# A change to a kernel

A Trainium2 kernel in raw Bass. Each change is traced through the code before it is run; then its result is given, and at the end why.

## The inputs

From the reference program:

~~~python
kernel_name = 'mk_flamingo_gated_d2_seqx_r4_8e3410'
~~~

The reference program's inputs, by name, type and shape:

~~~text
x: float32 [16, 100, 256]
ctx_1024: float32 [16, 361, 256]
g_xattn: float32 [2]
g_ffn: float32 [2]
L0_xattn_wq: float32 [256, 256]
L0_xattn_bq: float32 [256]
L0_xattn_wk: float32 [256, 256]
L0_xattn_bk: float32 [256]
L0_xattn_wv: float32 [256, 256]
L0_xattn_bv: float32 [256]
L0_xattn_wo: float32 [256, 256]
L0_xattn_bo: float32 [256]
L0_xattn_w1: float32 [256, 1024]
L0_xattn_b1: float32 [1024]
L0_xattn_w2: float32 [1024, 256]
L0_xattn_b2: float32 [256]
L0_xattn_g1: float32 [256]
L0_xattn_be1: float32 [256]
L0_xattn_g2: float32 [256]
L0_xattn_be2: float32 [256]
L0_ffn_gate_w: float32 [256, 8]
L0_ffn_gate_b: float32 [8]
L0_ffn_w1: float32 [8, 256, 512]
L0_ffn_b1: float32 [8, 512]
L0_ffn_w2: float32 [8, 256, 512]
L0_ffn_b2: float32 [8, 512]
L0_ffn_wg: float32 [8, 512, 512]
L0_ffn_bg: float32 [8, 512]
L0_ffn_w3: float32 [8, 512, 256]
L0_ffn_b3: float32 [8, 256]
L1_xattn_Wq_w: float32 [256, 256]
L1_xattn_Wq_b: float32 [256]
L1_xattn_Wk_w: float32 [256, 256]
L1_xattn_Wk_b: float32 [256]
L1_xattn_Wv_w: float32 [256, 256]
L1_xattn_Wv_b: float32 [256]
L1_xattn_Wo_w: float32 [256, 256]
L1_xattn_Wo_b: float32 [256]
L1_ffn_norm_scale: float32 [256]
L1_ffn_wg: float32 [256, 16]
L1_ffn_bg: float32 [16]
L1_ffn_w1: float32 [16, 256, 512]
L1_ffn_b1: float32 [16, 512]
L1_ffn_w2: float32 [16, 256, 256]
L1_ffn_b2: float32 [16, 256]
~~~

## The kernel

This version passes the check below. Parts that the changes do not touch are left out, as marked.

~~~python
from contextlib import ExitStack
import concourse.bass as bass
from concourse import mybir
ALU = mybir.AluOpType
ACT = mybir.ActivationFunctionType
F32 = mybir.dt.float32
BF16 = mybir.dt.bfloat16
I32 = mybir.dt.int32
U32 = mybir.dt.uint32
AX = mybir.AxisListType
P = 128
NT, TQ, D = 16, 100, 256
# ... lines 13 to 16 left out
KD = D // P
DFF = 1024
FD = DFF // P
QUAD = 4
NQ = NT // QUAD
N4 = QUAD * TQ
NTOK = NT * TQ
PADK = 3 * KMAX
EPS = 1e-5
E0, TOP0, F0 = 8, 2, 512
E1, TOP1, F1 = 16, 4, 256
NB0 = (NTOK * TOP0 + E0 * (P - 1)) // P
NB1 = (NTOK * TOP1 + E1 * (P - 1)) // P
W0 = 2 * (KD * F0) + 4 * F0 + 4 * D
W1 = KD * 2 * F1 + 2 * D
CNT = NTOK // P + 1
C_ID, C_TRI, C_ONE, C_MASK, C_PE, C_HALF, C_PART = 0, 128, 256, 384, 392, 393, 394
C_THR, C_IOTA, C_REV0, C_REV1 = 395, 395 + CNT, 395 + CNT + P, 395 + CNT + P + E0
C_N = C_REV1 + 16
A_U, A_UT = 36864, 30720
# ... lines 37 to 41 left out
A_XN = E1 * W1
# ... lines 43 to 48 left out
        self.eng, self.sem, self.base, self.n = eng, sem, 0, 0
# ... lines 50 to 55 left out
def build(nc, a, out):
    with ExitStack() as ctx:
# ... lines 58 to 60 left out
        def sem(name):
            if name not in sems:
                sems[name] = ctx.enter_context(nc.semaphore(name))
            return sems[name]
        PS = ctx.enter_context(nc.psum_tensor("PS", [P, 8, 512], F32))
        AR = sb("arena", [P, E0 * W0])
        X = sb("X", [P, NT, D])
        CST = sb("consts", [P, C_N])
# ... lines 69 to 72 left out
        WORK = sb("work", [P, 4096])
        ST6 = sb("bn_stats", [P, NT, 6])
        MV = sb("mean_var", [P, NT, 2])
        RS = sb("rstd", [P, NT])
# ... lines 77 to 82 left out
        SMH = sb("head_sum", [P, 3, TQ])
        GW = sb("gate_w", [P, KD, 16 + 8])
        GB = sb("gate_b", [P, 16 + 8])
        GATE = sb("gates", [P, 4, NT])
        EBI = sb("block_expert", [P, NB1], I32)
        TOK = sb("token_of_row", [P, NB1], U32)
        PAIR = sb("pair_of_row", [P, NB1], U32)
        OHB = sb("block_onehot", [P, NB1], BF16)
        OHX = sb("onehot_rows", [P, 4, P], BF16)
        XS = [nc.dram_tensor(f"tokens{l}", (NTOK, D), F32, kind="Internal").ap() for l in range(2)]
        YS = [nc.dram_tensor(f"pairs_y{l}", (NTOK * top + nb * P, D), F32, kind="Internal").ap()
              for l, (top, nb) in enumerate([(TOP0, NB0), (TOP1, NB1)])]
        IDN = CST[:, C_ID:C_ID + P]
# ... lines 96 to 107 left out
        U = ar(A_U, NT, D)
# ... lines 109 to 122 left out
        XN = ar(A_XN, NT, D)
        NSC = ar(A_NS, D)
        ATV = [AT[:, i, :].rearrange("p (k t) -> p k t", k=KD) for i in range(2)]
        def wk(off, n):
            return WORK[:, off:off + n]
        PB = [wk(2 * PADK * i, 2 * PADK).rearrange("p (j k) -> p j k", j=2) for i in range(4)]
        def results(l, t, n=1):
            top = TOP0 if l == 0 else TOP1
            v = wk((t % 8) * top * D, n * top * D) if l == 0 else ar(A_XN + t * top * D, n * top * D)
            return v.rearrange("p (k d) -> p k d", d=D)
        def pair_codes(l, top, nb):
            n = top * NT
            if l == 0:
                o = (wk(0, n * P // 2), wk(n * P // 2, n * nb), wk(n * P // 2 + n * nb, n * nb // 2))
            else:
                o = (AR[:, A_U:A_U + n * P // 2], AR[:, A_UT:A_UT + n * nb], AR[:, A_XN:A_XN + n * nb // 2])
            pr, pb, eq = (v.bitcast(BF16) for v in o)
            return (pr.rearrange("p (n r) -> p n r", r=P), pb.rearrange("p (n c b) -> p n c b", c=2, b=nb),
                    eq.rearrange("p (n b) -> p n b", b=nb))
        block = ctx.enter_context(nc.Block())
        @block.sync
        def _(sp):
            def load(dst, src, name):
                sp.dma_start(dst, src).then_inc(sem(name), 16)
            def wload(dst, src, name, k):
                load(dst, src.rearrange("(k p) n -> p k n", k=k), name)
# ... lines 149 to 160 left out
            for q in range(NQ):
                t = slice(q * QUAD, (q + 1) * QUAD)
                load(X[0:TQ, t, :], a["x"][t].rearrange("b p d -> p b d"), f"in_x{q}")
            load(CST[:], a["consts"], "in_const")
            load(COLS[:], a["cols"], "in_cols")
            load(TG[:], a["gates"].partition_broadcast(P), "in_gates")
            for i, n in enumerate(["wq", "wk", "wv", "wo"]):
# ... lines 168 to 180 left out
            def tokens_out(l, src, ready, per_quad):
                rows = XS[l].rearrange("(t p) d -> p t d", p=TQ)
                for q in range(NQ):
                    sp.wait_ge(sem(ready), per_quad(q))
                    load(rows[:, q * QUAD:(q + 1) * QUAD, :], src[0:TQ, q * QUAD:(q + 1) * QUAD, :], f"tokens_out{l}")
            def attn_ctx(l):
                with sp.Fori(0, (NT - 2) // 2) as r:
                    for h in range(2):
                        sp.wait_ge(sem(f"v_done{l}"), 6 * r + 3 * (h + 1))
                        ctx_tile(2 * r + h + 2, h, f"in_ct{h}" + ("" if l == 0 else "b"))
            attn_ctx(0)
            sp.wait_ge(sem("bias_zeroed"), 1)
# ... lines 193 to 198 left out
            tokens_out(0, U, "ln_out", lambda q: 2 * NQ + 2 * (q + 1))
            sp.wait_ge(sem("ff_added"), NT)
            expert0(PRE0, "in_e0")
            sp.wait_ge(sem("ln_out"), 4 * NQ)
            for e in range(PRE0 + 1, E0 - 2):
                expert0(e, "in_e0")
            sp.wait_ge(sem("logit_done0"), 1)
            expert0(E0 - 2, "in_e0")
            sp.wait_ge(sem("tokens_out0"), 16 * NQ)
            expert0(E0 - 1, "in_e0")
            def results_back(l, top, nb):
                for par in range(2):
                    n = len([i for i in range(nb) if i % 2 == par])
                    sp.wait_ge(sem(f"y_out{l}_{par}"), 16 * n)
                rows = YS[l][0:NTOK * top].rearrange("(u p) d -> p u d", p=TQ)
# ... lines 214 to 220 stand in the diff
                wload([WQ, WK, WV, WO][i], a["L1_xattn_" + n], "in_w4b", KD)
            load(BC[0], a["L1_xattn_Wv_b"].partition_broadcast(P), "in_w4b")
            load(BC[1], a["L1_xattn_Wo_b"].partition_broadcast(P), "in_w4b")
            ctx_tile(0, 0, "in_ct0b")
            results_back(0, TOP0, NB0)
            ctx_tile(1, 1, "in_ct1b")
            for e in range(PRE1):
                expert1(e, "in_e1")
            attn_ctx(1)
            sp.wait_ge(sem("wo_added1"), NT + 1)
            load(NSC, a["L1_ffn_norm_scale"].partition_broadcast(P), "in_nsc")
            for e in range(PRE1, E1):
                expert1(e, "in_e1")
            tokens_out(1, XN, "xn_out", lambda q: QUAD * (q + 1))
            results_back(1, TOP1, NB1)
            for q in range(NQ):
                sp.wait_ge(sem("y_used1"), TOP1 * QUAD * (q + 1))
                t = slice(q * QUAD, (q + 1) * QUAD)
                load(out[t].rearrange("b p d -> p b d"), X[0:TQ, t, :], "out_done")
            sp.wait_ge(sem("out_done"), 16 * NQ)
        @block.gpsimd
        def _(pool):
# ... lines 243 to 246 left out
            def rstd(n, t0=0, nt=NT):
                pool.wait_ge(sem("ln_var"), n)
                r = RS[0:TQ, t0:t0 + nt]
                nc.gpsimd.tensor_tensor(r, r, CST[0:TQ, C_HALF:C_HALF + 1].to_broadcast([TQ, nt]),
                                        ALU.pow).then_inc(sem("ln_rstd"), 1)
            def blockdiag(l, b, par, wait):
                if wait:
                    pool.wait_ge(sem(f"s_done{l}"), (8 if l == 0 else 3) * (b - 1))
                for c in range(KD):
                    q = QT[:, c, bass.ds(b * TQ, TQ)].rearrange("p (a t) -> p a t", a=1)
                    m = CST[:, C_MASK:C_MASK + 8].unsqueeze(2)
                    nc.gpsimd.tensor_tensor(QB[par][:, c], q.to_broadcast([P, 8, TQ]),
                                            m.to_broadcast([P, 8, TQ]), ALU.mult).then_inc(sem(f"qb_done{l}"), 1)
            def blocks_io(l, nb):
                lag = 2 if l == 0 else 3
                def fetch(i):
                    nc.gpsimd.indirect_dma_start(
                        out=wk((i % 2) * D, D), out_offset=None, in_=XS[l],
                        in_offset=bass.IndirectOffsetOnAxis(ap=TOK[:, i:i + 1], axis=0),
                    ).then_inc(sem(f"in_blk{l}_{i % 2}"), 16)
                def store(i):
                    pool.wait_ge(sem(f"y_ready{l}"), i + 1)
                    nc.gpsimd.indirect_dma_start(
                        out=YS[l], out_offset=bass.IndirectOffsetOnAxis(ap=PAIR[:, i:i + 1], axis=0),
                        in_=wk(3584 + (i % 2) * D, D), in_offset=None,
                    ).then_inc(sem(f"y_out{l}_{i % 2}"), 16)
                pool.wait_ge(sem(f"rows_known{l}"), 1)
# ... lines 274 to 279 stand in the diff
                    if i >= lag:
# ... lines 281 to 286 stand in the diff
                blockdiag(l, 1, 1, False)
                pool.wait_ge(sem(f"q_evac{l}"), 2 * NQ)
            rstd(1)
            first_blockdiags(0)
            with pool.Fori(0, (NT - 2) // 2) as r:
                for h in range(2):
                    blockdiag(0, 2 * r + h + 2, h, True)
            rstd(2)
            pool.wait_ge(sem("wo_added0"), NT)
            nc.gpsimd.memset(WORK[0:96, 0:2048 + 2 * F1 + D], 0.0).then_inc(sem("bias_zeroed"), 1)
# ... lines 297 to 302 stand in the diff
            for q in range(NQ):
                rstd(11 + q, q * QUAD, QUAD)
            def head_weights(b, par, wait, more):
                for ch, (k0, kn) in enumerate(KCH):
                    pool.wait_ge(sem("rcp_done1"), 3 * b + ch + 1)
                    e = EH[ch][0:kn].rearrange("p a (h t) -> p (a h) t", h=QUAD)
                    r = SMH[0:kn, ch, :].rearrange("p (a t) -> p a t", a=1)
                    nc.gpsimd.tensor_tensor(e, e, r.to_broadcast([kn, H, TQ]), ALU.mult).then_inc(sem("p_done1"), 1)
                    if ch == 1 and more:
                        blockdiag(1, b + 2, par, wait)
            first_blockdiags(1)
            with pool.Fori(0, (NT - 2) // 2) as r:
                for h in range(2):
                    head_weights(2 * r + h, h, True, True)
# ... lines 317 to 323 stand in the diff
            act.wait_ge(sem("in_gates"), 16)
            nc.scalar.activation(TG[:], TG[:], ACT.Tanh).then_inc(sem("tg_ready"), 1)
            act.wait_ge(sem("in_cols"), 16)
            def t_evac(n, g, c, bank):
                act.wait_ge(sem("tr_done"), 2 * NQ * n + KD * g + c + 1)
                nc.scalar.activation(UT[:, c, g * N4:(g + 1) * N4], PS[:, bank, 0:N4],
                                     ACT.Identity).then_inc(sem("tr_evac"), 1)
            def transposes(n):
                for g in range(NQ):
                    for c in range(KD):
                        t_evac(n, g, c, (KD * g + c) % 4)
            def k_evac(l, b, par, m, bank=None):
                act.wait_ge(sem(f"k_done{l}"), 2 * b + m + 1)
                nc.scalar.activation(KT[par][:, m, :], PS[:, bank or (7 if l == 0 else 6 + m), 0:NK], ACT.Identity,
                                     bias=COLS[:, (2 if l == 0 else 14) + m:(3 if l == 0 else 15) + m]
                                     ).then_inc(sem(f"k_evac{l}"), 1)
            def o_evac(l, b, par):
                per = 8 if l == 0 else 3
                act.wait_ge(sem(f"pv_done{l}"), per * (b + 1))
                src = PS[:, 6, 0:KD * TQ] if l == 0 else PS[:, 4:6, 0:TQ]
                dst = AT[:, par, :] if l == 0 else ATV[par]
                nc.scalar.activation(dst, src, ACT.Identity).then_inc(sem(f"o_evac{l}"), 1)
# ... lines 346 to 416 left out
            def gate_exp(l, top):
                act.wait_ge(sem(f"top_ready{l}"), 1)
                nc.scalar.activation(GATE[0:TQ, 0:top], GATE[0:TQ, 0:top], ACT.Exp).then_inc(sem(f"gate_exp{l}"), 1)
            gate_exp(0, TOP0)
            def partition_code(l, top, nb):
                act.wait_ge(sem(f"block_code{l}"), 1)
                _, pb, eq = pair_codes(l, top, nb)
                nc.scalar.activation(pb[0:TQ, :, 0, :], eq[0:TQ], ACT.Identity,
                                     scale=CST[0:TQ, C_PART:C_PART + 1]).then_inc(sem(f"part_code{l}"), 1)
            partition_code(0, TOP0, NB0)
            za, zt, s = wk(1024, 512), wk(2048, 512), wk(2560, 512)
            def xt_evac(l, i, par):
                act.wait_ge(sem(f"xt_done{l}"), i + 1)
                nc.scalar.activation(wk(512 + par * D, D), PS[:, 4, 0:D], ACT.Identity).then_inc(sem(f"xt_evac{l}"), 1)
            def y_evac(l, i, par, wait):
                act.wait_ge(sem(f"y_done{l}"), i + 1)
                if wait is not None:
                    act.wait_ge(sem(f"y_out{l}_{par}"), wait)
                nc.scalar.activation(wk(3584 + par * D, D), PS[:, 3, 0:D], ACT.Identity).then_inc(sem(f"y_ready{l}"), 1)
            def blocks0(i, par, first, last, yw):
                act.wait_ge(sem("a_done"), i + 1)
                nc.scalar.activation(za, PS[:, 0, :], ACT.Identity).then_inc(sem("a_copied"), 1)
                if not first:
                    act.wait_ge(sem("st_done"), i)
                    nc.scalar.activation(wk(3072, 512), PS[:, 6, :], ACT.Identity).then_inc(sem("st_evac"), 1)
# ... lines 442 to 453 left out
            R0 = (NB0 - 4) // 2
# ... lines 455 to 457 left out
            for i in range(2 * R0 + 3, NB0):
                blocks0(i, i % 2, False, i == NB0 - 1, 16 * ((i - 1) // 2))
            act.wait_ge(sem("st_done"), NB0)
            nc.scalar.activation(wk(3072, 512), PS[:, 6, :], ACT.Identity).then_inc(sem("st_evac"), 1)
            y_evac(0, NB0 - 1, (NB0 - 1) % 2, 16 * ((NB0 - 1) // 2))
# ... lines 463 to 484 left out
            gate_exp(1, TOP1)
            partition_code(1, TOP1, NB1)
            def blocks1(i, par, xt, st, yw):
# ... lines 488 to 490 left out
                nc.scalar.activation(wk(1280, D), wk(1024, D), ACT.Sigmoid, scale=1.702).then_inc(sem("sig_ready"), 1)
                if yw is not None:
                    y_evac(1, i - 2, par, yw)
                if st:
                    act.wait_ge(sem("st_done1"), i)
                    nc.scalar.activation(wk(3072, D), PS[:, 6, 0:D], ACT.Identity).then_inc(sem("st_evac1"), 1)
# ... lines 497 to 501 left out
            R1 = (NB1 - 5) // 2
# ... lines 503 to 505 left out
            for i in range(2 * R1 + 4, NB1):
                blocks1(i, i % 2, i + 1 < NB1, True, 16 * ((i - 2) // 2))
            y_evac(1, NB1 - 2, NB1 % 2, 16 * ((NB1 - 2) // 2))
            act.wait_ge(sem("st_done1"), NB1)
            nc.scalar.activation(wk(3072, D), PS[:, 6, 0:D], ACT.Identity).then_inc(sem("st_evac1"), 1)
            y_evac(1, NB1 - 1, (NB1 - 1) % 2, 16 * ((NB1 - 1) // 2))
        @block.vector
        def _(dve):
            link = Chain(dve, sem("v_chain"))
            dve.wait_ge(sem("in_const"), 16)
            def stats(t, src):
                nc.vector.bn_stats(ST6[0:TQ, t, :], src[0:TQ, t, :]).then_inc(sem("bn_done"), 1)
            def variance(t0, nt):
                st = ST6[0:TQ, t0:t0 + nt]
                me, mo, m2e, m2o = (st[:, :, c] for c in (1, 4, 2, 5))
                mean, dif, rs = MV[0:TQ, t0:t0 + nt, 0], MV[0:TQ, t0:t0 + nt, 1], RS[0:TQ, t0:t0 + nt]
                link(nc.vector.tensor_tensor(mean, me, mo, ALU.add))
                link(nc.vector.tensor_scalar(mean, mean, 0.5, None, ALU.mult))
                link(nc.vector.tensor_tensor(dif, me, mo, ALU.subtract))
                link(nc.vector.scalar_tensor_tensor(out=dif, in0=dif, scalar=0.25, in1=dif, op0=ALU.mult, op1=ALU.mult))
                link(nc.vector.tensor_tensor(rs, m2e, m2o, ALU.add))
                link(nc.vector.scalar_tensor_tensor(out=dif, in0=rs, scalar=1.0 / D, in1=dif, op0=ALU.mult, op1=ALU.add))
                nc.vector.tensor_scalar(rs, dif, EPS, None, ALU.add).then_inc(sem("ln_var"), 1)
            def apply(q, src, gamma=None, beta=None):
                for t in range(q * QUAD, (q + 1) * QUAD):
                    ins = nc.vector.tensor_scalar(U[0:TQ, t, :], src[0:TQ, t, :], MV[0:TQ, t, 0:1],
                                                  RS[0:TQ, t:t + 1], ALU.subtract, ALU.mult)
                if gamma is not None:
                    link(ins)
                    v = U[0:TQ, q * QUAD:(q + 1) * QUAD, :]
                    link(nc.vector.tensor_tensor(v, v, gamma[0:TQ].unsqueeze(1).to_broadcast([TQ, QUAD, D]), ALU.mult))
                    ins = nc.vector.tensor_tensor(v, v, beta[0:TQ].unsqueeze(1).to_broadcast([TQ, QUAD, D]), ALU.add)
                ins.then_inc(sem("ln_out"), 1)
            def norm(bn, rstd, src, gamma=None, beta=None):
                dve.wait_ge(sem("bn_done"), bn)
                variance(0, NT)
                dve.wait_ge(sem("ln_rstd"), rstd)
                for q in range(NQ):
                    apply(q, src, gamma, beta)
# ... lines 545 to 553 left out
            for t in range(NT):
                if t % QUAD == 0:
                    dve.wait_ge(sem(f"in_x{t // QUAD}"), 16)
                stats(t, X)
            dve.wait_ge(sem("bn_done"), NT)
            variance(0, NT)
            dve.wait_ge(sem("ln_rstd"), 1)
            apply(0, X)
# ... lines 562 to 565 left out
            for q in range(1, NQ):
                apply(q, X)
            ch0 = Chain(dve, sem("attn_chain0"))
            def p_norm(b, g, ch):
                dve.wait_ge(sem("exp_done"), 8 * b + g + 1)
                ch(nc.vector.reciprocal(RCP[0:TQ, g % 4, :], SUM[0:TQ, g % 4, :]))
                for j in range(2):
                    v = PB[g % 4][0:TQ, j, 0:NK]
                    ins = nc.vector.tensor_scalar(v, v, RCP[0:TQ, g % 4, j:j + 1], None, ALU.mult)
                ins.then_inc(sem("p_done"), 1)
            def wo_add0(b, par):
# ... lines 577 to 580 left out
                u = U[0:TQ, b, :]
                nc.vector.tensor_tensor(u, u, TMP[0:TQ, par, :], ALU.add).then_inc(sem("wo_added0"), 1)
                dve.wait_ge(sem("wo_added0"), b + 1)
                stats(b, U)
            def attn0(b, par, first, last, ch):
                for g in range(8):
                    n = 8 * b + g
                    dve.wait_ge(sem("s_done0"), n + 1)
                    nc.vector.tensor_reduce(NMX[0:TQ, 2 * g:2 * g + 2], PS[0:TQ, 2 * (g % 2):2 * (g % 2) + 2, 0:NK],
                                            axis=AX.X, op=ALU.max, negate=True).then_inc(sem("mx_done"), 1)
# ... lines 591 to 608 left out
            norm(2 * NT, 2, U, BC[2], BC[3])
# ... lines 610 to 617 left out
            for br, o, n in ((BR0, 0, 3 * F0 + D), (BR1, 2048, 2 * F1 + D)):
                three_parts(br[0:96], wk(o, n)[0:96])
            dve.wait_ge(sem("tg_ready"), 1)
            for q in range(NQ):
                for t in range(q * QUAD, (q + 1) * QUAD):
# ... lines 623 to 626 left out
                    u = U[0:TQ, t, :]
                    nc.vector.tensor_tensor(u, u, TMP[0:TQ, t % 2, :], ALU.add).then_inc(sem("ff_added"), 1)
                    dve.wait_ge(sem("ff_added"), t + 1)
                    stats(t, U)
                dve.wait_ge(sem("bn_done"), 2 * NT + 2 * QUAD * q + QUAD)
                variance(q * QUAD, QUAD)
                dve.wait_ge(sem("ln_rstd"), 3 + 2 * q)
                apply(q, U, BC[5], BC[6])
                dve.wait_ge(sem("ln_out"), 2 * NQ + 2 * q + 1)
                x, u = (v[0:TQ, q * QUAD:(q + 1) * QUAD, :] for v in (X, U))
                link(nc.vector.scalar_tensor_tensor(out=x, in0=u, scalar=TG[0:TQ, 0:1], in1=x, op0=ALU.mult, op1=ALU.add))
                for t in range(q * QUAD, (q + 1) * QUAD):
                    stats(t, X)
                dve.wait_ge(sem("bn_done"), 2 * NT + 2 * QUAD * (q + 1))
                variance(q * QUAD, QUAD)
                dve.wait_ge(sem("ln_rstd"), 4 + 2 * q)
                apply(q, X)
            dve.wait_ge(sem("ln_out"), 4 * NQ)
            def route(l, top, E, nb, stride, logit_ps):
                NE = NT * E
                c0 = 0 if l == 0 else E0
                L, SC, M, A, B, C, POS = (wk(o * 256, NE) for o in range(7))
                OH = [wk((7 + k) * 256, NE) for k in range(top)]
                v3 = lambda t, n=TQ: t[0:n].rearrange("p (t e) -> p t e", e=E)
                dve.wait_ge(sem("in_gw"), 16 * 4)
                dve.wait_ge(sem(f"logit_done{l}"), 1)
                link(nc.vector.tensor_tensor(v3(L), v3(logit_ps), GB[0:TQ, c0:c0 + E].unsqueeze(1).to_broadcast([TQ, NT, E]), ALU.add))
                rev = CST[0:TQ, (C_REV0 if l == 0 else C_REV1):(C_REV0 if l == 0 else C_REV1) + E].unsqueeze(1).to_broadcast([TQ, NT, E])
                for k in range(top):
                    link(nc.vector.tensor_reduce(GATE[0:TQ, k, :], v3(L), axis=AX.X, op=ALU.max))
                    link(nc.vector.tensor_tensor(v3(SC), v3(L), GATE[0:TQ, k, :].unsqueeze(2).to_broadcast([TQ, NT, E]), ALU.is_equal))
                    link(nc.vector.tensor_tensor(v3(SC), v3(SC), rev, ALU.mult))
                    link(nc.vector.tensor_reduce(RS[0:TQ], v3(SC), axis=AX.X, op=ALU.max))
                    link(nc.vector.tensor_tensor(v3(OH[k]), v3(SC), RS[0:TQ].unsqueeze(2).to_broadcast([TQ, NT, E]), ALU.is_equal))
                    if k + 1 < top:
                        link(nc.vector.scalar_tensor_tensor(out=L[0:TQ], in0=OH[k][0:TQ], scalar=-3.0e38, in1=L[0:TQ],
                                                            op0=ALU.mult, op1=ALU.add))
                    if k:
                        src = OH[0] if k == 1 else M
                        ins = nc.vector.tensor_tensor(M[0:TQ], src[0:TQ], OH[k][0:TQ], ALU.add)
                        if k == top - 1:
# ... lines 668 to 671 left out
                link(nc.vector.tensor_copy(RS[0:TQ], GATE[0:TQ, 0, :]))
                nc.vector.tensor_tensor(GATE[0:TQ, 0:top], GATE[0:TQ, 0:top], RS[0:TQ].unsqueeze(1).to_broadcast([TQ, top, NT]),
                                        ALU.subtract).then_inc(sem(f"top_ready{l}"), 1)
                dve.wait_ge(sem(f"gate_exp{l}"), 1)
                link(nc.vector.tensor_reduce(RS[0:TQ], GATE[0:TQ, 0:top].rearrange("p k t -> p t k"), axis=AX.X, op=ALU.add))
                link(nc.vector.reciprocal(RS[0:TQ], RS[0:TQ]))
                link(nc.vector.tensor_scalar(RS[0:TQ], RS[0:TQ], TG[0:TQ, 2 + l:3 + l], None, ALU.mult))
                link(nc.vector.tensor_tensor(GATE[0:TQ, 0:top], GATE[0:TQ, 0:top], RS[0:TQ].unsqueeze(1).to_broadcast([TQ, top, NT]), ALU.mult))
                dve.wait_ge(sem(f"rank_done{l}"), 1)
                link(nc.vector.tensor_copy(C, PS[:, 1, 0:NE]))
                src, dst = C, A
                s = 1
                while s < NT:
                    link(nc.vector.tensor_tensor(dst[:, s * E:NE], src[:, s * E:NE], src[:, 0:NE - s * E], ALU.add))
                    link(nc.vector.tensor_copy(dst[:, 0:s * E], src[:, 0:s * E]))
                    src, dst = dst, (B if dst is A else A)
                    s *= 2
                cnt = src[:, NE - E:NE]
                link(nc.vector.tensor_tensor(POS, src, C, ALU.subtract))
                link(nc.vector.tensor_tensor(POS[0:TQ], POS[0:TQ], PS[0:TQ, 0, 0:NE], ALU.add))
                big = wk(11 * 256, 1040)
                cmp = big[:, 0:E * CNT].rearrange("p (e c) -> p e c", c=CNT)
                link(nc.vector.tensor_tensor(cmp, cnt.unsqueeze(2).to_broadcast([P, E, CNT]),
                                             CST[:, C_THR:C_THR + CNT].unsqueeze(1).to_broadcast([P, E, CNT]), ALU.is_gt))
                NBK, S1, S2 = (SC[:, o * E:(o + 1) * E] for o in range(3))
                link(nc.vector.tensor_reduce(NBK, cmp, axis=AX.X, op=ALU.add))
                src, dst, s = NBK, S1, 1
                while s < E:
                    link(nc.vector.tensor_tensor(dst[:, s:E], src[:, s:E], src[:, 0:E - s], ALU.add))
                    link(nc.vector.tensor_copy(dst[:, 0:s], src[:, 0:s]))
                    src, dst = dst, (S2 if dst is S1 else S1)
                    s *= 2
                link(nc.vector.tensor_tensor(dst, src, NBK, ALU.subtract))
                link(nc.vector.tensor_scalar(dst, dst, float(P), None, ALU.mult))
                link(nc.vector.tensor_tensor(v3(POS), v3(POS), dst[0:TQ].unsqueeze(1).to_broadcast([TQ, NT, E]), ALU.add))
                NP = top * NT
                slot, blk, pos = (wk(3872 + o * 64, NP)[0:TQ] for o in range(3))
# ... lines 709 to 723 stand in the diff
                link(nc.vector.scalar_tensor_tensor(out=pos, in0=blk, scalar=-float(P), in1=slot, op0=ALU.mult, op1=ALU.add))
                if l:
                    dve.wait_ge(sem("tokens_out1"), 16 * NQ)
                pr, pb, eq = pair_codes(l, top, nb)
                nc.vector.tensor_tensor(eq[0:TQ], blk.unsqueeze(2).to_broadcast([TQ, NP, nb]),
                                        CST[0:TQ, C_IOTA:C_IOTA + nb].unsqueeze(1).to_broadcast([TQ, NP, nb]),
                                        ALU.is_equal).then_inc(sem(f"block_code{l}"), 1)
# ... lines 731 to 743 stand in the diff
                link(nc.vector.tensor_scalar(t, t, ROUND, None, ALU.add))
# ... lines 745 to 751 stand in the diff
                link(nc.vector.scalar_tensor_tensor(out=u, in0=u, scalar=float(TQ), in1=p1, op0=ALU.mult, op1=ALU.add))
                link(nc.vector.tensor_scalar(p1, p1, 0.0, None, ALU.is_equal))
                link(nc.vector.tensor_tensor(spare, spare, p1, ALU.mult))
                link(nc.vector.tensor_tensor(u, u, spare, ALU.add))
                link(nc.vector.tensor_scalar(u, u, -1.0, None, ALU.add))
                nc.vector.tensor_copy(PAIR[:, 0:nb], u).then_inc(sem(f"rows_known{l}"), 1)
            route(0, TOP0, E0, NB0, W0, PS[:, 6, 0:NT * E0])
            def onehot(l, i, slot, done):
                if done is not None:
                    dve.wait_ge(sem(f"y_done{l}"), done)
                nc.vector.tensor_copy(OHX[0:96, slot, :], OHB[0:96, bass.ds(i, 1)].to_broadcast([96, P])).then_inc(
                    sem(f"oh_ready{l}"), 1)
            def blocks0(i, par, more):
                dve.wait_ge(sem("ab_done0"), i + 1)
                dve.wait_ge(sem("a_copied"), i + 1)
                nc.vector.tensor_tensor(wk(1536, 512), wk(1024, 512), PS[:, 1, :], ALU.mult).then_inc(sem("z_ready"), 1)
                if more:
                    onehot(0, i + 1, 1 - par, i)
            onehot(0, 0, 0, None)
            onehot(0, 1, 1, None)
            blocks0(0, 0, False)
            R = (NB0 - 2) // 2
            with dve.Fori(0, R) as r:
                for h in range(2):
                    blocks0(2 * r + h + 1, 1 - h, True)
# ... lines 777 to 796 stand in the diff
                if q == 0:
                    dve.wait_ge(sem("in_w4b"), 16 * 6)
                    link(nc.vector.tensor_scalar(ONE3[0:96], CST[0:96, C_PE:C_PE + 1].to_broadcast([96, P]), 0.0, None,
                                                 ALU.is_equal))
                    three_parts(BVO[0:96], ar(A_BC, 2 * D)[0:96])
                    nc.vector.memset(TMP[:, 0, 0:1], 0.0).then_inc(sem("wo_added1"), 1)
                if q:
                    dve.wait_ge(sem("ln_rstd"), 10 + q)
                    apply(q - 1, X)
            combine(0, TOP0)
            dve.wait_ge(sem("ln_rstd"), 10 + NQ)
            apply(NQ - 1, X)
            ch1 = Chain(dve, sem("attn_chain1"))
            def head_sum(b, c):
                kn = KCH[c][1]
                dve.wait_ge(sem("exp_done1"), 3 * b + c + 1)
                e = EH[c][0:kn].rearrange("p a (h t) -> p t (a h)", h=QUAD)
                nc.vector.tensor_reduce(SMH[0:kn, c, :], e, axis=AX.X, op=ALU.add).then_inc(sem("hsum_done1"), 1)
                dve.wait_ge(sem("hsum_done1"), 3 * b + c + 1)
                nc.vector.reciprocal(SMH[0:kn, c, :], SMH[0:kn, c, :]).then_inc(sem("rcp_done1"), 1)
            def wo_add1(b, par):
                dve.wait_ge(sem("wo_done1"), b + 1)
                x = X[0:TQ, b, :]
                nc.vector.scalar_tensor_tensor(out=x, in0=PS[0:TQ, 7, 0:D], scalar=TG[0:TQ, 1:2], in1=x,
                                               op0=ALU.mult, op1=ALU.add).then_inc(sem("wo_added1"), 1)
                dve.wait_ge(sem("wo_added1"), b + 2)
                stats(b, X)
            def attn1(b, par, first, last):
                for c, (k0, kn) in enumerate(KCH):
# ... lines 826 to 828 left out
                    nc.vector.tensor_reduce(MXH[0:kn], s4.rearrange("p a h t -> p t a h"), axis=AX.XY,
# ... lines 830 to 833 left out
                    for bk in range(4):
                        ins = nc.vector.tensor_tensor(EH[c][0:kn, bk, :].rearrange("p (h t) -> p h t", h=QUAD), s4[:, bk],
                                                      MXH[0:kn].unsqueeze(1).to_broadcast([kn, QUAD, TQ]), ALU.subtract)
                        ins.then_inc(sem("sub_done1"), 1)
                    if c or not first:
                        head_sum(*((b, c - 1) if c else (b - 1, 2)))
                    if c == 2 and not first:
                        wo_add1(b - 1, 1 - par)
            attn1(0, 0, True, False)
            with dve.Fori(0, (NT - 2) // 2) as r:
                for h in range(2):
                    attn1(2 * r + h + 1, 1 - h, False, False)
            attn1(NT - 1, 1, False, True)
            head_sum(NT - 1, 2)
            wo_add1(NT - 1, 1)
# ... lines 849 to 869 stand in the diff
            dve.wait_ge(sem("xn_out"), NT)
            route(1, TOP1, E1, NB1, W1, PS[:, 6, 0:NT * E1])
            for i in range(4):
                onehot(1, i, i, None)
            ch = Chain(dve, sem("blk_chain1"))
            def blocks1(i, par, slot, done, ch):
                dve.wait_ge(sem("ab_done1"), i + 1)
                nc.vector.tensor_scalar(wk(1024, D), PS[:, par, 0:D], 7.0, None, ALU.min).then_inc(sem("a_min"), 1)
                dve.wait_ge(sem("a_min"), i + 1)
                nc.vector.tensor_scalar(wk(1536, D), PS[:, par, D:2 * D], 7.0, -7.0, ALU.min, ALU.max).then_inc(
                    sem("b_clip"), 1)
                dve.wait_ge(sem("b_clip"), i + 1)
                ch(nc.vector.scalar_tensor_tensor(out=wk(1792, D), in0=wk(1536, D), scalar=1.0, in1=wk(1024, D),
                                                  op0=ALU.add, op1=ALU.mult))
                dve.wait_ge(sem("sig_ready"), i + 1)
                nc.vector.tensor_tensor(wk(2560 + par * D, D), wk(1792, D), wk(1280, D), ALU.mult).then_inc(sem("s_ready1"), 1)
# ... lines 886 to 889 left out
            R = (NB1 - 4) // 4
# ... lines 891 to 896 left out
            for i in range(4 * R + 2, NB1):
                blocks1(i, i % 2, (i + 2) % 4 if i + 2 < NB1 else None, i - 1, ch)
            combine(1, TOP1)
        @block.tensor
        def _(pe):
            mm = nc.tensor.matmul
            pe.wait_ge(sem("in_const"), 16)
            def transposes(n, src, ready, per_quad, quads=range(NQ), b0=0, banks=4):
                for g in quads:
                    pe.wait_ge(sem(ready), per_quad(g))
                    for c in range(KD):
# ... lines 908 to 910 left out
                        for j in range(QUAD):
                            ins = nc.tensor.transpose(PS[:, b0 + i % banks, j * TQ:(j + 1) * TQ],
                                                      src[0:TQ, g * QUAD + j, c * P:(c + 1) * P], IDN[0:TQ, 0:TQ])
# ... lines 914 to 945 left out
            def attn_start(l, n, ready):
# ... lines 947 to 954 left out
                for g in range(NQ):
                    transposes(n, U, "ln_out", ready, [g])
# ... lines 957 to 1044 left out
            for q in range(NQ):
                transposes(1, U, "ln_out", lambda g: NQ + g + 1, [q], 6, 2)
# ... lines 1047 to 1063 left out
            def logits(l, n, E):
                c0 = 0 if l == 0 else E0
                pe.wait_ge(sem("in_gw"), 16 * 4)
                for t in range(NT):
                    if t % QUAD == 0:
                        pe.wait_ge(sem("tr_evac"), 2 * NQ * n + 2 * (t // QUAD + 1))
                    for k in range(KD):
                        ins = mm(PS[0:TQ, 6, t * E:(t + 1) * E], UT[:, k, t * TQ:(t + 1) * TQ], GW[:, k, c0:c0 + E],
                                 start=(k == 0), stop=(k == KD - 1))
                ins.then_inc(sem(f"logit_done{l}"), 1)
                pe.wait_ge(sem(f"mask_ready{l}"), 1)
                M = wk(2 * 256, NT * E)
                mm(PS[0:TQ, 0, 0:NT * E], CST[0:TQ, C_TRI:C_TRI + TQ], M[0:TQ], start=True, stop=True)
                mm(PS[:, 1, 0:NT * E], CST[0:TQ, C_ONE:C_ONE + P], M[0:TQ], start=True, stop=True).then_inc(
                    sem(f"rank_done{l}"), 1)
            def find_tokens(l, top, nb):
                pr, pb, _ = pair_codes(l, top, nb)
                pe.wait_ge(sem(f"part_code{l}"), 1)
# ... lines 1082 to 1087 stand in the diff
            transposes(2, U, "ln_out", lambda g: 2 * NQ + 2 * (g + 1))
            logits(0, 2, E0)
            find_tokens(0, TOP0, NB0)
            def x_transpose(l, i, par, w):
                pe.wait_ge(sem(f"in_blk{l}_{par}"), w)
                for c in range(KD):
                    ins = nc.tensor.transpose(PS[:, 4, c * P:(c + 1) * P], wk(par * D + c * P, P), IDN)
                ins.then_inc(sem(f"xt_done{l}"), 1)
            def row(o, n):
                return AR[:, bass.ds(o, n)]
            def expert_of(i, E, stride):
                return pe.value_load(EBI[0:1, bass.ds(i, 1)], min_val=0, max_val=(E - 1) * stride)
            def y_proj(l, off, nk, o3, br, brc, par):
                mm(PS[:, 3, 0:D], OHX[0:96, par, :], br[0:96, brc:brc + D], start=True, stop=False)
                for k in range(nk):
                    ins = mm(PS[:, 3, 0:D], wk(3072 + k * P, P), row(off + o3 + k * D, D), start=False, stop=(k == nk - 1))
                ins.then_inc(sem(f"y_done{l}"), 1)
            def ab0(i, par, first):
# ... lines 1106 to 1110 left out
                for m in range(2):
                    mm(PS[:, m, :], OHX[0:96, par, :], BR0[0:96, m * F0:(m + 1) * F0], start=True, stop=False)
                    for k in range(KD):
                        ins = mm(PS[:, m, :], wk(512 + par * D + k * P, P), row(off + m * 1024 + k * F0, F0),
                                 start=False, stop=(k == KD - 1))
                    ins.then_inc(sem("a_done" if m == 0 else "ab_done0"), 1)
            def t4(src, bank, name, waits):
                for s_, v in waits:
                    pe.wait_ge(sem(s_), v)
                for k in range(4):
                    ins = nc.tensor.transpose(PS[:, bank, k * P:(k + 1) * P], wk(src + k * P, P), IDN)
                ins.then_inc(sem(name), 1)
            def blocks0(i, par, first, last, w):
# ... lines 1124 to 1138 left out
                for k in range(4):
                    ins = mm(PS[:, 2, :], wk(2048 + k * P, P), row(off + 2048 + k * F0, F0), start=False, stop=(k == 3))
# ... lines 1141 to 1145 left out
            R = (NB0 - 2) // 2
# ... lines 1147 to 1149 left out
            for i in range(2 * R + 1, NB0):
                blocks0(i, i % 2, False, i == NB0 - 1, 16 * ((i + 1) // 2 + 1))
            t4(2560, 6, "st_done", [("s_ready", NB0)])
            off = expert_of(NB0 - 1, E0, W0)
            pe.wait_ge(sem("st_evac"), NB0)
            pe.wait_ge(sem("y_ready0"), NB0 - 1)
            y_proj(0, off, 4, 4096, BR0, 3 * F0, (NB0 - 1) % 2)
# ... lines 1157 to 1216 left out
            transposes(4, XN, "xn_out", lambda g: QUAD * (g + 1))
            logits(1, 4, E1)
            find_tokens(1, TOP1, NB1)
            def ab1(i, par, slot, first):
# ... lines 1221 to 1226 left out
                for k in range(KD):
                    ins = mm(PS[:, par, :], wk(512 + par * D + k * P, P), row(off + k * 512, 512), start=False,
                             stop=(k == KD - 1))
                ins.then_inc(sem("ab_done1"), 1)
            def st1(i, par):
                pe.wait_ge(sem("s_ready1"), i + 1)
                for k in range(2):
                    ins = nc.tensor.transpose(PS[:, 6, k * P:(k + 1) * P], wk(2560 + par * D + k * P, P), IDN)
# ... lines 1235 to 1247 left out
            R = (NB1 - 4) // 4
# ... lines 1249 to 1255 left out
            for i in range(4 * R + 2, NB1):
                ab1(i, i % 2, i % 4, False)
                if i + 1 < NB1:
# ... lines 1259 to 1261 left out
            y1(NB1 - 2, (NB1 - 2) % 4)
            st1(NB1 - 1, (NB1 - 1) % 2)
            y1(NB1 - 1, (NB1 - 1) % 4)
def constants():
# ... lines 1266 to 1272 left out
    c[:, C_PE] = p % 32
    c[:, C_HALF] = -0.5
    c[:, C_THR:C_THR + CNT] = P * np.arange(CNT)
    c[:, C_PART] = p + 1
    c[:, C_IOTA:C_IOTA + P] = p
# ... lines 1278 to 1280 left out
def kernel(**inputs):
# ... lines 1282 to 1289 left out
    arrays["cols"] = np.concatenate([cols(g["L0_xattn_bq"]), cols(g["L0_xattn_bk"]), cols(g["L0_xattn_b1"]),
                                     cols(g["L1_xattn_Wq_b"]), cols(g["L1_xattn_Wk_b"])], axis=1)
    for n in ["wq", "wk", "wv", "wo", "w1", "w2", "bv", "bo", "g1", "be1", "b2", "g2", "be2"]:
# ... lines 1293 to 1312 left out
    return r.results[0]["out_0"]
~~~

## The check

Each version is built for the chip and then run in the instruction-level simulator with its race detector on. The run must end, and the outputs must be finite and agree with the reference within bounds. A version can fail by a data race, a semaphore race, a deadlock, NaN or inf, wrong values, a read of memory that it has not written, or a refusal by the build. The simulator fills memory that was never written with NaN and refuses most reads of bytes that still belong to an earlier tile.

## Change 1, to the kernel above

~~~diff
--- before.py
+++ after.py
@@ -214,7 +214,7 @@
                 step = 1 if l == 0 else 2
                 for t in range(0, NT, step):
                     if l == 0 and t >= 8:
-                        sp.wait_ge(sem("y_used0"), top * (t - 7))
+                        sp.wait_ge(sem("y_used0"), top * ((t - 8) // 2 * 2 + 2))
                     load(results(l, t, step)[0:TQ], rows[:, t * top:(t + step) * top, :], f"y_back_{t // step % 8}")
             sp.wait_ge(sem("y_ready0"), NB0)
             for i, n in enumerate(["Wq_w", "Wk_w", "Wv_w", "Wo_w"]):
@@ -274,6 +274,7 @@
                 pool.wait_ge(sem(f"tokens_out{l}"), 16 * NQ)
                 fetch(0)
                 fetch(1)
+                pool.wait_ge(sem(f"rows_known{l}"), 2)
                 for i in range(nb - 2):
                     pool.wait_ge(sem(f"xt_done{l}"), i + 1)
                     fetch(i + 2)
@@ -281,6 +282,14 @@
                         store(i - lag)
                 for i in range(nb - 2 - lag, nb):
                     store(i)
+            def tile_codes(l, top, nb):
+                pool.wait_ge(sem(f"block_code{l}"), 1)
+                _, pb, eq = pair_codes(l, top, nb)
+                for k in range(top):
+                    g = slice(k * NT, (k + 1) * NT)
+                    f = CST[0:TQ, C_IOTA + k:C_IOTA + top * NT:top].unsqueeze(2).to_broadcast([TQ, NT, nb])
+                    nc.gpsimd.tensor_tensor(pb[0:TQ, g, 1, :], eq[0:TQ, g, :], f, ALU.mult).then_inc(
+                        sem(f"tile_code{l}"), 1)
             def first_blockdiags(l):
                 pool.wait_ge(sem(f"q_evac{l}"), 2)
                 blockdiag(l, 0, 0, False)
@@ -297,6 +306,7 @@
             for q in range(NQ):
                 rstd(3 + 2 * q, q * QUAD, QUAD)
                 rstd(4 + 2 * q, q * QUAD, QUAD)
+            tile_codes(0, TOP0, NB0)
             blocks_io(0, NB0)
             for i in range(2):
                 nc.gpsimd.memset(VP[i], 0.0).then_inc(sem("vp_zeroed"), 1)
@@ -317,7 +327,11 @@
             head_weights(NT - 2, 0, False, False)
             head_weights(NT - 1, 1, False, False)
             rstd(11 + NQ)
-            rstd(12 + NQ)
+            pool.wait_ge(sem("ln_var"), 12 + NQ)
+            v = MV[0:TQ, :, 1]
+            nc.gpsimd.tensor_tensor(v, v, CST[0:TQ, C_HALF:C_HALF + 1].to_broadcast([TQ, NT]),
+                                    ALU.pow).then_inc(sem("ln_rstd"), 1)
+            tile_codes(1, TOP1, NB1)
             blocks_io(1, NB1)
         @block.scalar
         def _(act):
@@ -709,15 +723,18 @@
                 for k in range(top):
                     link(nc.vector.tensor_tensor(OH[k][0:TQ], OH[k][0:TQ], POS[0:TQ], ALU.mult))
                     link(nc.vector.tensor_reduce(slot[:, k * NT:(k + 1) * NT], v3(OH[k]), axis=AX.X, op=ALU.add))
-                be = big[:, 0:nb * E].rearrange("p (i e) -> p i e", e=E)
-                link(nc.vector.tensor_tensor(be, src.unsqueeze(1).to_broadcast([P, nb, E]),
-                                             CST[:, C_IOTA:C_IOTA + nb].unsqueeze(2).to_broadcast([P, nb, E]), ALU.is_le))
-                ebf = M[:, 0:nb]
-                link(nc.vector.tensor_reduce(ebf, be, axis=AX.X, op=ALU.add))
-                link(nc.vector.tensor_scalar(ebf, ebf, float(E - 1), None, ALU.min))
-                link(nc.vector.tensor_scalar(OHB[:, 0:nb], ebf, CST[:, C_PE:C_PE + 1], None, ALU.is_equal))
-                link(nc.vector.tensor_scalar(EBI[:, 0:nb], ebf, float(stride), None, ALU.mult))
-                nc.vector.tensor_copy(L[0:TQ, 0:1], RS[0:TQ, 0:1]).then_inc(sem(f"slots_ready{l}"), 1)
+                def block_experts():
+                    be = big[:, 0:nb * E].rearrange("p (i e) -> p i e", e=E)
+                    link(nc.vector.tensor_tensor(be, src.unsqueeze(1).to_broadcast([P, nb, E]),
+                                                 CST[:, C_IOTA:C_IOTA + nb].unsqueeze(2).to_broadcast([P, nb, E]), ALU.is_le))
+                    ebf = M[:, 0:nb]
+                    link(nc.vector.tensor_reduce(ebf, be, axis=AX.X, op=ALU.add))
+                    link(nc.vector.tensor_scalar(ebf, ebf, float(E - 1), None, ALU.min))
+                    link(nc.vector.tensor_scalar(OHB[:, 0:nb], ebf, CST[:, C_PE:C_PE + 1], None, ALU.is_equal))
+                    link(nc.vector.tensor_scalar(EBI[:, 0:nb], ebf, float(stride), None, ALU.mult))
+                    nc.vector.tensor_copy(L[0:TQ, 0:1], RS[0:TQ, 0:1]).then_inc(sem(f"slots_ready{l}"), 1)
+                if l == 0:
+                    block_experts()
                 link(nc.vector.tensor_scalar(blk, slot, 1.0 / P, 0.5 / P - 0.5, ALU.mult, ALU.add))
                 link(nc.vector.tensor_scalar(blk, blk, ROUND, None, ALU.add))
                 link(nc.vector.tensor_scalar(blk, blk, -ROUND, None, ALU.add))
@@ -731,13 +748,13 @@
                 dve.wait_ge(sem(f"block_code{l}"), 1)
                 for k in range(top):
                     g = slice(k * NT, (k + 1) * NT)
-                    nc.vector.tensor_tensor(pb[0:TQ, g, 1, :], eq[0:TQ, g, :],
-                                            CST[0:TQ, C_IOTA + k:C_IOTA + NP:top].unsqueeze(2).to_broadcast([TQ, NT, nb]), ALU.mult)
                     nc.vector.tensor_tensor(pr[0:TQ, g, :], pos[:, g].unsqueeze(2).to_broadcast([TQ, NT, P]),
                                             CST[0:TQ, C_IOTA:C_IOTA + P].unsqueeze(1).to_broadcast([TQ, NT, P]),
                                             ALU.is_equal).then_inc(sem(f"row_code{l}"), 1)
+                if l:
+                    block_experts()
                 dve.wait_ge(sem(f"tokens_found{l}"), 1)
-                u, p1, t, spare = (wk(o * 128, nb) for o in range(4))
+                u, p1, t, spare = (wk(3072 + o * P, nb) for o in range(4))
                 link(nc.vector.tensor_copy(p1, PS[:, 5, 0:nb]))
                 link(nc.vector.tensor_copy(u, PS[:, 5, nb:2 * nb]))
                 link(nc.vector.tensor_scalar(t, u, 1.0 / top, 0.5 / top - 0.5, ALU.mult, ALU.add))
@@ -745,7 +762,7 @@
                 link(nc.vector.tensor_scalar(t, t, -ROUND, None, ALU.add))
                 link(nc.vector.scalar_tensor_tensor(out=t, in0=t, scalar=float(TQ), in1=p1, op0=ALU.mult, op1=ALU.add))
                 link(nc.vector.tensor_scalar(t, t, -1.0, 0.0, ALU.add, ALU.max))
-                link(nc.vector.tensor_copy(TOK[:, 0:nb], t))
+                nc.vector.tensor_copy(TOK[:, 0:nb], t).then_inc(sem(f"rows_known{l}"), 1)
                 link(nc.vector.tensor_scalar(spare, CST[:, C_IOTA:C_IOTA + nb], float(P), CST[:, C_PART:C_PART + 1],
                                              ALU.mult, ALU.add))
                 link(nc.vector.tensor_scalar(spare, spare, float(NTOK * top), None, ALU.add))
@@ -777,20 +794,25 @@
             for i in range(2 * R + 1, NB0):
                 blocks0(i, i % 2, i + 1 < NB0)
             def combine(l, top):
-                for t in range(NT):
+                n = 0
+                for t0 in range(0, NT, 2):
                     for k in range(top):
-                        n = t * top + k
-                        if k == 0:
-                            j, w = (t // 2, 3) if l else (t % 8, t // 8 + 1)
-                            dve.wait_ge(sem(f"y_back_{j}"), 16 * w)
-                        nc.vector.scalar_tensor_tensor(out=X[0:TQ, t, :], in0=results(l, t)[0:TQ, k, :],
-                                                       scalar=GATE[0:TQ, k, t:t + 1], in1=X[0:TQ, t, :],
-                                                       op0=ALU.mult, op1=ALU.add).then_inc(sem(f"y_used{l}"), 1)
-                        dve.wait_ge(sem(f"y_used{l}"), n + 1)
+                        for t in (t0, t0 + 1):
+                            if k == 0:
+                                j, w = (t // 2, 3) if l else (t % 8, t // 8 + 1)
+                                dve.wait_ge(sem(f"y_back_{j}"), 16 * w)
+                            else:
+                                dve.wait_ge(sem(f"y_used{l}"), n - 1)
+                            nc.vector.scalar_tensor_tensor(out=X[0:TQ, t, :], in0=results(l, t)[0:TQ, k, :],
+                                                           scalar=GATE[0:TQ, k, t:t + 1], in1=X[0:TQ, t, :],
+                                                           op0=ALU.mult, op1=ALU.add).then_inc(sem(f"y_used{l}"), 1)
+                            n += 1
                     if l == 0:
-                        stats(t, X)
-                        if t % QUAD == QUAD - 1:
-                            norm_between(t // QUAD)
+                        dve.wait_ge(sem("y_used0"), n)
+                        stats(t0, X)
+                        stats(t0 + 1, X)
+                        if t0 % QUAD == QUAD - 2:
+                            norm_between(t0 // QUAD)
             def norm_between(q):
                 dve.wait_ge(sem("bn_done"), 4 * NT + QUAD * (q + 1))
                 variance(q * QUAD, QUAD)
@@ -849,21 +871,20 @@
             dve.wait_ge(sem("bn_done"), 6 * NT)
             variance(0, NT)
             dve.wait_ge(sem("ln_rstd"), 11 + NQ)
-            RS2, var = SMH[0:TQ, 0, 0:NT], MV[0:TQ, :, 1]
-            link(nc.vector.tensor_copy(RS2, RS[0:TQ]))
-            link(nc.vector.tensor_tensor(var, var, RS2, ALU.mult))
-            link(nc.vector.tensor_tensor(var, var, RS2, ALU.mult))
+            var = MV[0:TQ, :, 1]
+            link(nc.vector.tensor_tensor(var, var, RS[0:TQ], ALU.mult))
+            link(nc.vector.tensor_tensor(var, var, RS[0:TQ], ALU.mult))
+            nc.vector.tensor_scalar(var, var, EPS, None, ALU.add).then_inc(sem("ln_var"), 1)
             for q in range(NQ):
                 for t in range(q * QUAD, (q + 1) * QUAD):
                     ins = nc.vector.tensor_scalar(U[0:TQ, t, :], X[0:TQ, t, :], MV[0:TQ, t, 0:1], RS[0:TQ, t:t + 1],
                                                   ALU.subtract, ALU.mult)
                 ins.then_inc(sem("ln_out"), 1)
             dve.wait_ge(sem("ln_out"), 6 * NQ)
-            nc.vector.tensor_scalar(RS[0:TQ], var, EPS, None, ALU.add).then_inc(sem("ln_var"), 1)
             dve.wait_ge(sem("ln_rstd"), 12 + NQ)
             dve.wait_ge(sem("in_nsc"), 16)
             for t in range(NT):
-                nc.vector.scalar_tensor_tensor(out=XN[0:TQ, t, :], in0=U[0:TQ, t, :], scalar=RS[0:TQ, t:t + 1],
+                nc.vector.scalar_tensor_tensor(out=XN[0:TQ, t, :], in0=U[0:TQ, t, :], scalar=MV[0:TQ, t, 1:2],
                                                in1=NSC[0:TQ], op0=ALU.mult, op1=ALU.mult).then_inc(sem("xn_out"), 1)
             link(nc.vector.scalar_tensor_tensor(out=X[0:TQ], in0=U[0:TQ], scalar=TG[0:TQ, 3:4], in1=X[0:TQ],
                                                 op0=ALU.mult, op1=ALU.add))
@@ -1082,6 +1103,7 @@
                 for n in range(top * NT):
                     if n % NT == 0:
                         pe.wait_ge(sem(f"row_code{l}"), n // NT + 1)
+                        pe.wait_ge(sem(f"tile_code{l}"), n // NT + 1)
                     ins = mm(PS[:, 5, 0:2 * nb], pr[0:TQ, n, :], pb[0:TQ, n].rearrange("p c b -> p (c b)"),
                              start=(n == 0), stop=(n == top * NT - 1))
                 ins.then_inc(sem(f"tokens_found{l}"), 1)
~~~

### Trace

Step 1. Inventory of the hunks.
- sp `results_back`: the threshold on `y_used0` for l=0.
- pool `blocks_io`: a second wait, `rows_known` >= 2, after `fetch(0)` and `fetch(1)`.
- pool `tile_codes`: new. Reads `eq` and CST, writes `pb[..., 1, :]`, increments the new `tile_code{l}`. Called before both `blocks_io` calls.
- pool: `rstd(12 + NQ)` becomes an in-place pow on `MV[:, :, 1]`.
- dve `route`: `block_experts` is deferred for l=1, the `pb` write is removed, scratch moves to `wk(3072 + o * P, nb)`, and the TOK copy increments `rows_known`.
- dve `combine`: tiles go in pairs, with a new order of the `y_used` increments.
- dve final norm: the RS2 copy is gone, and `ln_var` is incremented earlier.
- pe `find_tokens`: one more wait, on `tile_code`.

Step 2. Sizes. NB0 = 4216 // 128 = 32 and NB1 = 8432 // 128 = 65. For l=0, n=32: pr = WORK 0..2048, pb = 2048..3072, eq = 3072..3584. For l=1, n=64: pr = AR 36864..40960, pb = AR 30720..34880, eq = AR 24576..26656. The arena is 8 * 5120 = 40960 wide, so everything fits.

Step 3. `results_back` at l=0. Does the reload of a slot wait for both reads of its old tile? Slot t%8 held tile t-8. For t=8 and t=9 the threshold is 2*2 = 4; for t=10 it is 8; for t=15 it is 2*(6+2) = 16. Combine's first pair gives increments 1 (k0,t0), 2 (k0,t1), 3 (k1,t0), 4 (k1,t1). At 4 both tiles are consumed. The old threshold for t=8 was 2, which the new order would have met too early; the new one covers it. No cycle: the pair t0=8 waits `y_back_0` >= 32, whose load needs only `y_used0` >= 4.

Step 4. Waits inside combine. For k>0 the line is `dve.wait_ge(sem(f"y_used{l}"), n - 1)`. At (k1,t0), n=2, so it waits for 1, the increment of (k0,t0). At (k1,t1), n=3, it waits for 2, which is (k0,t1). With top=4, (k2,t0) has n=4 and waits 3, which is (k1,t0). The last, (k3,t1) of the last pair, has n=63 and waits 62, the value left by (k2,t1). Each accumulation into `X[0:TQ, t, :]` waits for the one before it on that tile. VectorE is a strict FIFO by the Trainium skill's PSUM page, so increments arrive in order. At l=0 `y_used0` >= n precedes both `stats`.

Step 5. Counts after combine. `norm_between` is called when t0 % 4 == 2, with q = t0 // 4, after 4(q+1) new stats; its wait `4 * NT + QUAD * (q + 1)` matches. For the outputs sp waits 16(q+1) on `y_used1`; two pairs of 8 make 16, and those cover exactly the quad's tiles. At l=1 j = t // 2 and w = 3 match one two-tile load after two l=0 loads per name.

Step 6. `tile_codes` before its operands? Pool waits `block_code` >= 1, incremented by the DVE instruction that writes `eq`. At l=0 the write lands on WORK 2048..3072, where OH (1792..2304) and `big` (from 2816) lived. Their readers are linked and come before `block_code`, and for l=0 `block_experts()` still precedes it. At l=1 the target begins with the UT region; its last reader there, the logits, is behind `logit_done1`, on which DVE waited. `eq` overlays XN, guarded by `tokens_out1` >= 64 and, for the PE transposes of XN, by the same logits.

Step 7. Is the operand legal and the product the same? All operands are SBUF, so GpSimd may take them. The slice `C_IOTA + k : C_IOTA + top * NT : top` has 16 entries for every k. Values reach 63, exact in bf16. ACT writes channel 0 of `pb` at the same time as Pool writes channel 1. The bytes are disjoint, and DVE made that same write beside ACT before.

Step 8. Does PE wait for all of it? At n=0,16,(32,48) it waits `row_code` and `tile_code` >= n//16+1. Pool increments once per k, top times. Pool reaches `tile_codes(0)` after `rstd(4 + 2q)` for q=3, and DVE needs that rstd before `route`. Nothing earlier in Pool depends on tokens. At l=1 it follows the pow. No cycle.

Step 9. Deferred `block_experts` at l=1. It reads `src` (in SC, WORK 256..512), `big` at 2816..3856 (65*16 = 1040 exactly) and M at 512. Is any overwritten in between? blk and pos sit at 3872 and up, and pr, pb and eq are in AR. Python's `src` is not reassigned in the printed lines between. The `slots_ready1` increment comes before DVE's wait on `tokens_found`. The whole of `find_tokens` is visible and does not wait on `slots_ready`, nor does `partition_code`. The waiter itself is in omitted lines.

Step 10. Scratch at 3072. For l=0, u, p1, t and spare occupy 3072..3488, over `eq`. Its readers are ACT (`part_code`) and Pool (`tile_code` 2), both awaited by PE before `tokens_found`. For l=1 they reach 3521, over the dead part of `big`, below 3872.

Step 11. Early fetch. TOK's copy raises `rows_known` to 1, then Pool fetches into WORK 0..512. Who still uses those bytes? At l=0 pr was read by PE before `tokens_found`. At l=1 L and SC are last touched by `block_experts`, ahead of TOK in DVE's FIFO. The remaining DVE work reads spare, u and p1 at 3072 and up. The unlinked TOK copy reads `t`, which no later line writes. An early `xt_evac` writes 512..768; M there is dead. Later ACT writes at 3072 and 3584 need `oh_ready`, which DVE gives only after `route`. Bank 5 was read by linked copies. PAIR is first read in `store`, behind `rows_known` >= 2. Both increments come from DVE in order.

Step 12. Final norm. `ln_var`: rstd(15) serves `variance`, then `var + EPS` makes 16, and Pool waits 12+4 = 16. Both multiplications read RS through links, and RS is no longer overwritten, so dropping RS2 is safe. Could Pool's write of `MV[0:TQ, :, 1]` hit DVE's reads of `MV[0:TQ, t, 0:1]`? The elements interleave but do not share bytes, much as the two `pb` channels do in step 7. DVE reads `MV[0:TQ, t, 1:2]` after `ln_rstd` >= 16. The value is (var*rstd^2 + eps)^-0.5, as before. `route` overwrites RS before reading it.

Step 13. No fault stands. The riskiest access is the early `fetch` into WORK 0..512 while DVE is still forming PAIR; `u, p1, t, spare = (wk(3072 + o * P, nb) ...)` closes it. What is left is uncertainty over omitted users of `rows_known` and `slots_ready`, and over interleaved writes. The forecast is a pass.

Verdict before the run: it passes the check (chance of passing: 87 in 100).

### Result

The version passed the check.

## Why change 1 passed

A near version failed with a data race:

~~~text
RaceCondition: Single-core race (core 0)
WRITE(work) without proper synchronization with prior op WRITE(work) which is DVE instruction #970, but this WRITE is only synchronized with DVE instructions through #968. The current op is SDMA packets on SWDGE queue 0 (qPoolDynamic) engines 0,1,2,3,4,5,6,7,8,9,10,11,12,13,14,15 (#1 on engine 0).
[cut]
~~~

From that version to this one:

~~~diff
--- before.py
+++ after.py
@@ -755,5 +755,5 @@
                     block_experts()
                 dve.wait_ge(sem(f"tokens_found{l}"), 1)
-                u, p1, t, spare = (wk(o * 128, nb) for o in range(4))
+                u, p1, t, spare = (wk(3072 + o * P, nb) for o in range(4))
                 link(nc.vector.tensor_copy(p1, PS[:, 5, 0:nb]))
                 link(nc.vector.tensor_copy(u, PS[:, 5, nb:2 * nb]))
~~~

The weak point is the early token fetch. `nc.vector.tensor_copy(TOK[:, 0:nb], t).then_inc(sem(f"rows_known{l}"), 1)` lets Pool pass its first wait while DVE still computes PAIR. `fetch(0)` and `fetch(1)` then write WORK 0..256 and 256..512. What DVE still touches after TOK is `spare`, `u` and `p1`, so these must lie outside 0..512. The line `u, p1, t, spare = (wk(3072 + o * P, nb) for o in range(4))` puts them at 3072, 3200, 3328 and 3456, ending at 3488 for layer 0 and 3521 for layer 1.

The near version differs only there. With `wk(o * 128, nb)`, `u` and `p1` lie in the bytes of `fetch(0)`, and `t` and `spare` in those of `fetch(1)`. Its message names an SDMA write of `work` on qPoolDynamic, ordered through DVE #968 but not with the DVE write #970. #968 is likely the TOK copy and #970 likely a later scratch write; the message does not name the lines. The second wait, `rows_known` >= 2, stands after both fetches, so it orders `store` and the later fetches, not these two. The deciding rule, from the message and the code, is that an increment covers only work up to its own instruction.

On a chip. No chip run of this version is shown, and a pass in the simulator leaves that open.

The trace in hindsight. Step 11, with step 10's addresses, decided it, and step 13 named the access that raced in the near version and the line in which that version differs. Recounted and correct: NB0 32, NB1 65, the `y_used0` thresholds 4, 8 and 16, the last combine wait 62, `ln_var` 16, and the scratch ends 3488 and 3521. One range in step 6 is loose: "OH (1792..2304)" spans the two 256-wide slots; with NE = 128 the tiles themselves are 1792..1920 and 2048..2176. The conclusion is unaffected. Step 9 left the waiter on `slots_ready1` to omitted lines, and step 11's ordering of ACT writes behind `oh_ready` rests partly on PE lines left out. The pass settles, for the simulator, those doubts and step 12's interleaved MV columns.

To carry over. When a semaphore increment is moved earlier so that a DMA can start sooner, list every buffer that the producer still reads or writes after that increment with no wait to order that use against the DMA, and check that the DMA's destination overlaps none of them.
